# A change to a kernel

A Trainium2 kernel in raw Bass. Each change is traced through the code before it is run; then its result is given, and at the end why.

## The inputs

From the reference program:

~~~python
kernel_name = 'mk_xattn_ffn_d1_seqx_r2_1772a6'
~~~

The reference program's inputs, by name, type and shape:

~~~text
x: float32 [4, 2048, 512]
ctx_1024: float32 [4, 154, 512]
L0_xattn_Wq: float32 [1024, 512]
L0_xattn_Wk: float32 [512, 512]
L0_xattn_Wv: float32 [256, 512]
L0_xattn_Wo: float32 [512, 512]
L0_xattn_lam: float32 []
L0_xattn_g: float32 [512]
L0_ffn_ln1_g: float32 [512]
L0_ffn_ln1_b: float32 [512]
L0_ffn_w1: float32 [2048, 512]
L0_ffn_b1: float32 [2048]
L0_ffn_ln2_g: float32 [2048]
L0_ffn_ln2_b: float32 [2048]
L0_ffn_w2: float32 [512, 2048]
L0_ffn_b2: float32 [512]
~~~

## The kernel

This version passes the check below. Parts that the changes do not touch are left out, as marked.

~~~python
import math
from contextlib import ExitStack
import concourse.bass as bass
from concourse import mybir
F32 = mybir.dt.float32
F16 = mybir.dt.float16
ALU = mybir.AluOpType
ACT = mybir.ActivationFunctionType
AX = mybir.AxisListType
P = 128
D = 512
KD = D // P
BATCH, T, S = 4, 2048, 154
H, KV, DH = 16, 8, 32
HID = 2048
JH = HID // P
TB = 512
TT = TB // P
NBLK = BATCH * T // TB
BLK_PER_BATCH = T // TB
UNITS = 2 * H
KUNITS = 2 * KV
QM = UNITS * DH // P
# ... lines 24 to 29 left out
WSCALE = 256.0
ASCALE = 16.0
EPS = 1e-5
LAMBDA_INIT = 0.8 - 0.6 * math.exp(-0.3 * 12)
UPB = 3
TBLK = -(-UNITS // UPB)
# ... lines 36 to 44 stand in the diff
    eng.wait_ge(sem, c * per + k)
def build(nc, x, ctx, wq, wk, wv, wo, lam, g, ln1_g, ln1_b, w1, b1, ln2_g, ln2_b, w2, b2, out):
    x_blk = x.rearrange("b t d -> (b t) d").rearrange("(c s p) d -> c p s d", s=TT, p=P)
    out_blk = out.rearrange("b t d -> (b t) d").rearrange("(c s p) d -> c p s d", s=TT, p=P)
    k_store = nc.dram_tensor("k_store", (BATCH, STKM, KUNITS, SPAD), F16, kind="Internal").ap()
    v_store = nc.dram_tensor("v_store", (BATCH, P, KV * DH + QM // 2 * P), F32, kind="Internal").ap()
    VM = KV * DH
    with ExitStack() as es:
        def sb(name, shape, dt):
            return es.enter_context(nc.sbuf_tensor(name, shape, dt))
        def sem(name):
            return es.enter_context(nc.semaphore(name))
        ps = es.enter_context(nc.psum_tensor("ps", [P, 8, 512], F32))
        B_SREST, B_Q, B_O, B_L = 4, 5, 6, 7
        B_H = 4
        wqT_hi, wqT_lo = sb("wqT_hi", [P, KD, 2 * H * DH], F16), sb("wqT_lo", [P, KD, 2 * H * DH], F16)
        woT_hi, woT_lo = sb("woT_hi", [P, KD, D], F16), sb("woT_lo", [P, KD, D], F16)
# ... lines 62 to 65 left out
        neglam = sb("neglam", [P, 1], F32)
# ... lines 67 to 75 left out
        g2_row, out_const = sb("g2_row", [P, D], F32), sb("out_const", [P, D], F32)
# ... lines 77 to 91 left out
        def part(words):
            cut[0] += words
            assert cut[0] <= 2 * HID * D // P
            return arena[:, cut[0] - words:cut[0]]
        x_in = part(TT * D).rearrange("p (s d) -> p s d", s=TT)
        x_res = part(TT * D).rearrange("p (s d) -> p s d", s=TT)
        xhat = part(TT * D).rearrange("p (s d) -> p s d", s=TT)
        probs_words = 2 * 5 * TB
        probs_raw = part(probs_words)
        probs = probs_raw.rearrange("p (b n t) -> p b n t", b=2, n=5)
        gelu_t = probs_raw[:, 0:2 * TB].rearrange("p (b t) -> p b t", b=2)
        gsq_t = probs_raw[:, 2 * TB:4 * TB].rearrange("p (b t) -> p b t", b=2)
# ... lines 104 to 115 stand in the diff
        k16 = rows16[:].rearrange("p e k t -> p (e k t)")[:, 0:2 * BATCH * SPAD].rearrange(
            "p (e b s) -> p e b s", e=2, b=BATCH)
        vec_rows = sq_acc[0:NV, 0:P]
        v_new = attn_raw[:, 4 * TB:4 * TB + VM + QM // 2 * P]
        b2_bcast = q16[:].rearrange("p a b t -> p (a b t)").bitcast(F32)[:, 0:2 * D].rearrange("p (e d) -> p e d", e=2)
        krows = k_att[0:2]
        ln2_16 = sb("ln2_16", [P, 2, 2, JH], F16)
# ... lines 123 to 133 left out
        scale_g, shift_g = sb("scale_g", [P, TT], F32), sb("shift_g", [P, TT], F32)
        s_ident0, s_ident, s_consts = sem("ident_zero"), sem("ident_ready"), sem("consts_ready")
        s_vec, s_vect, s_vecc = sem("vectors_loaded"), sem("vectors_transposed"), sem("vectors_copied")
        s_w1, s_w2 = sem("w1_loaded"), sem("w2_loaded")
        s_stage = [sem(f"stage_loaded{n}") for n in range(NSTG)]
        s_tile, s_tile_hi, s_tile_out = sem("tile_transposed"), sem("tile_hi"), sem("tile_out")
        s_gcol = sem("g_scaled")
        s_kv, s_k_hi, s_k_lo = sem("kv_product"), sem("k_hi"), sem("k_lo")
        s_kst, s_vst, s_vnew = sem("k_stored"), sem("v_stored"), sem("v_new")
        s_krows, s_v0 = sem("key_rows"), sem("v_cleared")
        s_abs, s_abssum, s_scale = sem("abs_summed"), sem("abs_total"), sem("scale_step")
        s_sign, s_tern, s_ternT = sem("sign_ready"), sem("ternary_ready"), sem("ternary_transposed")
        s_ternC = [sem("ternary_copied_even"), sem("ternary_copied_odd")]
        s_b1ln, s_l2, s_lnb, s_lnrow, s_bias, s_rows = (sem(n) for n in (
            "b1ln_split", "ln2_split", "ln2_spread", "ln2_product", "bias_ready", "rows_ready"))
        s_xin, s_xres, s_kmax, s_katt, s_vatt = (sem(n) for n in (
            "x_in_loaded", "x_res_loaded", "k_max_loaded", "k_att_loaded", "v_att_loaded"))
        s_st1, s_ag1, s_var1, s_rstd1, s_xhat1 = (sem(n) for n in (
            "ln1_stats", "ln1_aggr", "ln1_var", "ln1_rstd", "ln1_rows"))
        s_xt, s_xt_hi, s_xt_lo = sem("x_transposed"), sem("x_hi"), sem("x_lo")
        s_q, s_q_hi, s_q_lo = sem("q_product"), sem("q_hi"), sem("q_lo")
        s_pair_seen = sem("q_pair_seen")
# ... lines 156 to 163 stand in the diff
            "out_projected", "mid_ready", "ln2_stats", "ln2_aggr", "ln2_var", "ln2_rstd", "ln2_rows"))
        s_ht, s_ht_hi, s_ht_lo = sem("h_transposed"), sem("h_hi"), sem("h_lo")
        s_f1, s_gelu, s_gsq, s_gg_hi, s_gg_lo, s_acc = (sem(n) for n in (
            "hidden", "gelu", "gelu_square", "gelu_hi", "gelu_lo", "gelu_summed"))
        s_f2, s_sums, s_gln, s_rstd4, s_const, s_out, s_stored = (sem(n) for n in (
            "ffn_out", "gelu_sums", "gelu_ln_step", "gelu_rstd", "const_added", "out_ready", "out_stored"))
        s_gstep, s_gscaled, s_shift = sem("gelu_ln_small_step"), sem("gelu_ln_scaled"), sem("shift_added")
# ... lines 171 to 192 left out
        def _(sp):
# ... lines 194 to 229 left out
            def load_x_in(c):
                wait(sp, s_xhat1, c, TT, 0)
                sp.dma_start(x_in, x_blk[c]).then_inc(s_xin, 16)
            def load_x_res(c):
                wait(sp, s_stored, c, 16 * TT, 0)
                sp.dma_start(x_res, x_blk[c]).then_inc(s_xres, 16)
            def stack_queries(c, n, before):
                if before is None:
                    wait(sp, s_q_lo, c, QM, n + 1)
                else:
                    wait(sp, s_q_lo, c, QM, n + 1)
                    sp.sem_inc(s_pair_seen, 1)
                    wait(sp, s_s, before, 2 * QM, 2 * n + 2)
                for i in range(UPT):
                    for c3, e in enumerate((0, 1, 0)):
                        sp.dma_start(stack[DH * c3:DH * c3 + DH, UPT * ORDER[n] + i, :],
                                     q16[DH * i:DH * i + DH, n % 2, e, :]).then_inc(s_qst[n % 2], 16)
            def stack_maxima(c):
                wait(sp, s_nmc, c, 1, 1)
# ... lines 249 to 251 left out
            def store(c):
                for tt in range(TT):
                    wait(sp, s_out, c, TT, tt + 1)
                    sp.dma_start(out_blk[c][:, tt, :], x_res[:, tt, :]).then_inc(s_stored, 16)
            def iteration(i, ahead, ahead2):
                if ahead:
                    b = batch_of(i + 1)
                    load_k_max(i + 1, b)
# ... lines 260 to 269 stand in the diff
            setup()
            sp.wait_ge(s_tern, NTERN)
            sp.wait_ge(s_rows, 2)
# ... lines 273 to 281 stand in the diff
                iteration(i, True, True)
            iteration(NBLK - 2, True, False)
            iteration(NBLK - 1, False, False)
            sp.wait_ge(s_stored, NBLK * 16 * TT)
        @block.gpsimd
        def _(pool):
# ... lines 288 to 291 left out
                                   pattern=[[-1, P]], channel_multiplier=1).then_inc(s_ident, 1)
                pool.memset(neghalf[:], -0.5).then_inc(s_ident, 1)
                pool.wait_ge(s_ident, 2)
# ... lines 295 to 306 stand in the diff
                wait(pool, s_xhat2, c, TT, TT)
                for tt in range(TT):
                    ins = pool.tensor_tensor(x_res[:, tt, :], x_res[:, tt, :], out_const[:], ALU.add)
                ins.then_inc(s_const, 1)
            def sum_gelu(c, j):
                wait(pool, s_gsq, c, JH, j + 1)
                if j == 1:
                    wait(pool, s_sums, c, 1, 0)
                    for e, src in ((0, gelu_t), (1, gsq_t)):
                        ins = pool.tensor_tensor(acc[:, e, :], src[:, 0, :], src[:, 1, :], ALU.add)
                else:
                    wait(pool, s_acc, c, JH - 1, j - 1)
# ... lines 319 to 342 stand in the diff
                act.wait_ge(s_gcol, 1)
                for n, (_, rows, kind, at) in enumerate(tiles):
                    act.wait_ge(s_tile, n + 1)
                    bank = ps[:, n % 4, :].rearrange("p (k r) -> p k r", k=KD)
                    if kind == "ctx":
                        b, r = at
                        act.copy(ctxT[:, :, b, r:r + rows], bank[:, :, 0:rows]).then_inc(s_tile_hi, 1)
                    elif kind in ("wk", "wv"):
                        dst = wkT if kind == "wk" else wvT
                        act.copy(dst[:, :, at * P:(at + 1) * P], bank).then_inc(s_tile_hi, 1)
                    elif kind == "wq":
                        act.mul(wqT_hi[:, :, at * P:(at + 1) * P], bank, WSCALE).then_inc(s_tile_hi, 1)
# ... lines 355 to 359 left out
                for n, (m, pair) in enumerate(KGRP):
# ... lines 361 to 364 left out
                        act.wait_ge(s_v0, 1)
                    src = ps[:, n % 4, 0:2 * S].rearrange("p (b s) -> p b s", b=2)
                    act.copy(k16[:, 0, 2 * pair:2 * pair + 2, 0:S], src).then_inc(s_k_hi, 1)
# ... lines 368 to 382 stand in the diff
                if gi >= 2:
                    wait(act, s_pv, c, QM, gi - 1)
                act.activation(probs[:, buf, 0:2, :], ps[:, 0:2, :], ACT.Exp).then_inc(s_p, 1)
                wait(act, s_s, c, 2 * QM, 2 * gi + 2)
                act.activation(probs[:, buf, 2:5, :], ps[:, 2:5, :], ACT.Exp).then_inc(s_p, 1)
            def attn_hi(c, mp):
                wait(act, s_att, c, KD, mp + 1)
                act.mul(attn16[:, 0, mp, :], attn[:, mp % 2, :], ASCALE).then_inc(s_att_hi, 1)
                if mp >= 2:
                    wait(act, s_sqsum, c, KD - 1, mp - 1)
                act.activation(attn_sq[:, mp % 2, :], attn[:, mp % 2, :], ACT.Square).then_inc(s_sq, 1)
            def h_hi(c):
                wait(act, s_ht, c, 1, 1)
# ... lines 396 to 398 left out
            def gelu(c, j):
                wait(act, s_f1, c, JH, j + 1)
                if j >= 2:
                    wait(act, s_acc, c, JH - 1, max(1, j - 2))
                    wait(act, s_gg_lo, c, JH, j - 1)
                act.activation(gelu_t[:, j % 2, :], ps[:, B_H + j % 2, :], ACT.Gelu, bias=bias1[:, j:j + 1],
                               scale=wstep[:, 0:1]).then_inc(s_gelu, 1)
                wait(act, s_gelu, c, JH, j + 1)
                if j >= 3:
                    wait(act, s_f2, c, JH, j - 2)
# ... lines 409 to 437 stand in the diff
                dve.memset(ones[:], 1.0)
                dve.memset(ones_rest[:], 0.0)
                dve.memset(krows, MSCALE)
# ... lines 441 to 454 left out
                dve.tensor_scalar(neglam[:], neglam[:], -1.0, None, ALU.mult).then_inc(s_gcol, 1)
                for n, (_, rows, kind, at) in enumerate(tiles):
                    bank = ps[:, n % 4, :].rearrange("p (k r) -> p k r", k=KD)
                    if kind == "wq":
                        dve.wait_ge(s_tile_hi, n + 1)
                        cols = slice(at * P, (at + 1) * P)
                        dve.scalar_tensor_tensor(wqT_lo[:, :, cols], bank, WSCALE, wqT_hi[:, :, cols],
                                                 ALU.mult, ALU.subtract).then_inc(s_tile_out, 1)
                    elif kind == "wo":
                        dve.wait_ge(s_tile_hi, n + 1)
                        cols = slice(at * P, (at + 1) * P)
# ... lines 466 to 534 left out
                dve.scalar_tensor_tensor(out_const[:], ps[:, 1, :], wstep[:, 1:2], out_const[:], ALU.mult,
                                         ALU.add).then_inc(s_rows, 1)
                dve.wait_ge(s_bias, 1)
                dve.tensor_copy(b2_bcast[:, 0, 0:2 * JH], ps[:, 3, 0:2 * JH]).then_inc(s_bias, 1)
                parts = b2_bcast[:, 0, 0:2 * JH].rearrange("p (j e) -> p j e", e=2)
                dve.wait_ge(s_bias, 2)
                dve.tensor_tensor(b2_bcast[:, 1, 0:JH], parts[:, :, 0], parts[:, :, 1], ALU.add).then_inc(s_bias, 1)
                dve.wait_ge(s_bias, 3)
                dve.scalar_tensor_tensor(bias1, b2_bcast[:, 1, 0:JH], wstep[:, 0:1], bias1, ALU.mult,
                                         ALU.add).then_inc(s_bias, 1)
            def ln1_stats(c):
# ... lines 546 to 555 left out
                dve.tensor_scalar(var[:, 0, :], mv[:, 0, :, 1], EPS, None, ALU.add).then_inc(s_var1, 1)
            def ln1_rows(c, transposed):
                wait(dve, s_rstd1, c, 1, 1)
                if transposed:
                    wait(dve, *transposed)
# ... lines 561 to 576 stand in the diff
                wait(dve, s_t, c, NT, tb + 1)
                dve.tensor_reduce(negmax[:, tt, u0:u1],
                                  ps[:, B_O + tb % 2, 0:(u1 - u0) * S].rearrange("p (u s) -> p u s", s=S),
                                  AX.X, ALU.max, negate=True).then_inc(s_tmax, 1)
            def split_maxima(c):
                wait(dve, s_tmax, c, NT, NT)
                wait(dve, s_nmt, c, 1, 0)
                dve.tensor_scalar(negmax16[:, :, 0, :], negmax[:], 1.0 / MSCALE, None, ALU.mult).then_inc(s_nmhi, 1)
                wait(dve, s_nmhi, c, 1, 1)
                dve.scalar_tensor_tensor(negmax16[:, :, 1, :], negmax[:], 1.0 / MSCALE, negmax16[:, :, 0, :],
                                         ALU.mult, ALU.subtract).then_inc(s_nmlo, 1)
            def copy_maxima(c):
                wait(dve, s_nmt, c, 1, 1)
                wait(dve, s_nmst, c, 32, 0)
# ... lines 591 to 608 stand in the diff
                                         ALU.mult, ALU.subtract).then_inc(s_att_lo, 1)
            def mid_rows(c):
                wait(dve, s_rms, c, 1, 1)
                dve.tensor_scalar(var[:, 1, :], ps[:, B_Q, 0:TT], 1.0 / D, EPS, ALU.mult, ALU.add).then_inc(s_var2, 1)
                wait(dve, s_rstd2, c, 1, 1)
                dve.tensor_scalar(rms_scale[:], rstd[:, 1, :], (1.0 - LAMBDA_INIT) / (ASCALE * WSCALE), None,
                                  ALU.mult).then_inc(s_rsc, 1)
                wait(dve, s_rsc, c, 1, 1)
                wait(dve, s_xres, c, 16, 16)
                for tt in range(TT):
                    wait(dve, s_wo, c, TT, tt + 1)
                    dve.scalar_tensor_tensor(x_res[:, tt, :], ps[:, tt, :], rms_scale[:, tt:tt + 1], x_res[:, tt, :],
                                             ALU.mult, ALU.add).then_inc(s_mid, 1)
                    wait(dve, s_mid, c, TT, tt + 1)
                    dve.bn_stats(stats[:, 1, tt, :], x_res[:, tt, :]).then_inc(s_st2, 1)
# ... lines 624 to 629 left out
                dve.tensor_scalar(var[:, 2, :], mv[:, 1, :, 1], 1.0 + EPS, EPS * EPS, ALU.mult, ALU.add).then_inc(s_var3, 1)
                wait(dve, s_rstd3, c, 1, 1)
                for tt in range(TT):
                    dve.tensor_scalar(xhat[:, tt, :], x_res[:, tt, :], mv[:, 1, tt, 0:1], rstd[:, 2, tt:tt + 1],
                                      ALU.subtract, ALU.mult).then_inc(s_xhat2, 1)
            def h_lo(c):
                for k in range(KD):
                    wait(dve, s_ht_hi, c, KD, k + 1)
                    dve.scalar_tensor_tensor(rows16[:, 1, k, :], ps[:, B_H + k, :], g1_col[:, k:k + 1],
                                             rows16[:, 0, k, :], ALU.mult, ALU.subtract).then_inc(s_ht_lo, 1)
            def gelu_lo(c, j):
                wait(dve, s_gg_hi, c, JH, j + 1)
                dve.scalar_tensor_tensor(gg16[:, j % 3, 1, :], gelu_t[:, j % 2, :], g2_col[:, j:j + 1],
                                         gg16[:, j % 3, 0, :], ALU.mult, ALU.subtract).then_inc(s_gg_lo, 1)
            def finish(c):
                G = 4
                wait(dve, s_sums, c, 1, 1)
                dve.tensor_scalar(mean_g[:], ps[:, B_H, 0:TT], 1.0 / HID, None, ALU.mult).then_inc(s_gstep, 1)
                wait(dve, s_gstep, c, G, 1)
                dve.tensor_tensor(meansq_g[:], mean_g[:], mean_g[:], ALU.mult).then_inc(s_gstep, 1)
                wait(dve, s_gstep, c, G, 2)
                dve.scalar_tensor_tensor(var_g[:], ps[:, B_H, TT:2 * TT], 1.0 / HID, meansq_g[:], ALU.mult,
                                         ALU.subtract).then_inc(s_gstep, 1)
                wait(dve, s_gstep, c, G, 3)
                dve.tensor_scalar(var[:, 3, :], var_g[:], EPS, None, ALU.add).then_inc(s_gln, 1)
                wait(dve, s_rstd4, c, 1, 1)
# ... lines 656 to 713 stand in the diff
            iteration(NBLK - 2, True, False)
            iteration(NBLK - 1, False, False)
        @block.tensor
        def _(pe):
            def setup():
# ... lines 719 to 763 left out
                for half in range(2):
                    pe.wait_ge(s_ternC[half], NTERN // 2)
# ... lines 766 to 781 left out
                pe.wait_ge(s_rows, 2)
            def split_product(dst, w_hi, w_lo, r_hi, r_lo, first, last):
# ... lines 784 to 794 stand in the diff
                    ins.then_inc(s_xt, 1)
# ... lines 796 to 806 stand in the diff
                if tb == 0:
                    for half in range(2):
                        wait(pe, s_qst[half], c, QDMA * QM // 2, QDMA * QM // 2)
                    wait(pe, s_kmax, c, 16, 16)
                if tb >= 2:
                    wait(pe, s_tmax, c, NT, tb - 1)
                for w, u in enumerate(range(UPB * b, min(UPB * b + UPB, UNITS))):
                    ins = pe.matmul(ps[:, B_O + tb % 2, w * S:(w + 1) * S], stack[0:STK, u, tt * P:(tt + 1) * P],
                                    k_max[0:STK, key_unit(u), 0:S], start=True, stop=True)
                ins.then_inc(s_t, 1)
            def transpose_maxima(c):
                wait(pe, s_nmlo, c, 1, 1)
                for tt in range(TT):
                    ins = pe.transpose(ps[:, B_O, 0:TB // 2].bitcast(F16)[:, tt * P:(tt + 1) * P],
                                       negmax16[:, tt, :, :].rearrange("p e u -> p (e u)"), ident16[:])
                ins.then_inc(s_nmt, 1)
            def scores(c, gi):
# ... lines 824 to 830 stand in the diff
                    u = UPT * ORDER[gi] + i
                    ins = pe.matmul(ps[:, i, :], k_att[0:STKM, key_unit(u), 0:P], stack[0:STKM, u, :], start=True, stop=True)
                    if i == 1:
                        ins.then_inc(s_s, 1)
                for i in range(UPT):
                    u = UPT * ORDER[gi] + i
                    ins = pe.matmul(ps[DH * i:DH * i + DH, B_SREST, :], k_att[0:STKM, key_unit(u), P:SPAD],
                                    stack[0:STKM, u, :], start=True, stop=True)
                ins.then_inc(s_s, 1)
            def values(c, gi):
                m, buf = ORDER[gi] % (QM // 2), gi % 2
# ... lines 842 to 849 stand in the diff
                              start=True, stop=False)
                pe.matmul(ps[:, B_O, :], v_att[:, VM + m * P:VM + (m + 1) * P], probs[:, buf, 4, :], start=False, stop=True)
                for i in range(UPT):
                    pe.matmul(ps[DH * i:DH * i + DH, B_L, :], ones[:, 0:DH], probs[:, buf, i, :], start=True, stop=False)
                pe.matmul(ps[:, B_L, :], ones_rest[:], probs[:, buf, 4, :], start=False, stop=True).then_inc(s_pv, 1)
# ... lines 855 to 873 stand in the diff
                        ins = pe.transpose(ps[:, B_H + k, tt * P:(tt + 1) * P], xhat[:, tt, k * P:(k + 1) * P], ident[:])
                ins.then_inc(s_ht, 1)
            def hidden(c, j):
                if j == 0:
                    wait(pe, s_ht_lo, c, KD, KD)
                if j >= 2:
                    wait(pe, s_gelu, c, JH, j - 1)
# ... lines 881 to 885 left out
            def ffn_out(c, j):
                wait(pe, s_gg_lo, c, JH, j + 1)
                for tt in range(TT):
                    for e in range(2):
                        ins = pe.matmul(ps[:, tt, :], gg16[:, j % 3, e, tt * P:(tt + 1) * P], w2T[:, j, :],
                                        start=(j == 0 and e == 0), stop=(j == JH - 1 and e == 1))
                ins.then_inc(s_f2, 1)
            def gelu_sums(c):
                wait(pe, s_acc, c, JH - 1, JH - 1)
                for e in range(2):
                    for tt in range(TT):
# ... lines 897 to 940 stand in the diff
        "L0_ffn_b2"]
def kernel(**inputs):
# ... lines 943 to 956 left out
~~~

## The check

Each version is built for the chip and then run in the instruction-level simulator with its race detector on. The run must end, and the outputs must be finite and agree with the reference within bounds. A version can fail by a data race, a semaphore race, a deadlock, NaN or inf, wrong values, a read of memory that it has not written, or a refusal by the build. The simulator fills memory that was never written with NaN and refuses most reads of bytes that still belong to an earlier tile.

## Change 1, to the kernel above

~~~diff
--- before.py
+++ after.py
@@ -36,9 +36,17 @@
 NT = TT * TBLK
 TSTEP = 4
 ORDER = [m for p in range(QM // 2) for m in (p, p + QM // 2)]
+STEPS = [(w[0], int(w[1])) for w in (
+    "q0 s0 q1 s1 v0 s2 v1 s3 v2 q2 a0 s4 v3 s5 v4 q3 a1 s6 v5 s7 v6 q4 a2 v7 q5 q6 a3").split()]
+TFIRST = 1
+LN1_STEP = 9
+TLAST = TFIRST + -(-NT // TSTEP) - 1
 QDMA = 3 * UPT * 16
 def key_unit(u):
     return u // H * KV + (u % H) // (H // KV)
+def maxima_beside(j):
+    first = TSTEP * (j - TFIRST)
+    return list(range(max(first, 0), max(min(first + TSTEP, NT), 0)))
 def wait(eng, sem, c, per, k):
     if isinstance(c, int) and c * per + k <= 0:
         return
@@ -104,12 +112,14 @@
         gg16 = probs_raw[:, 4 * TB:7 * TB].bitcast(F16).rearrange("p (b e t) -> p b e t", b=3, e=2)
         acc = probs_raw[:, 7 * TB:9 * TB].rearrange("p (e t) -> p e t", e=2)
         attn16 = part(KD * TB).bitcast(F16).rearrange("p (e k t) -> p e k t", e=2, k=KD)
+        q32 = part(2 * TB).rearrange("p (b t) -> p b t", b=2)
+        xrows16 = part(KD * TB).bitcast(F16).rearrange("p (e k t) -> p e k t", e=2, k=KD)
         rows16 = sb("rows16", [P, 2, KD, TB], F16)
         q16 = sb("q16", [P, 2, 2, TB], F16)
-        attn_raw = sb("attn_raw", [P, 7 * TB], F32)
+        attn_raw = sb("attn_raw", [P, 9 * TB], F32)
         attn = attn_raw[:, 0:2 * TB].rearrange("p (b t) -> p b t", b=2)
         attn_sq = attn_raw[:, 2 * TB:4 * TB].rearrange("p (b t) -> p b t", b=2)
-        inv_l, first, second = (attn_raw[:, n * TB:(n + 1) * TB] for n in (4, 5, 6))
+        o_first, l_first, cross_a, cross_b, l_prod = (attn_raw[:, n * TB:(n + 1) * TB] for n in range(4, 9))
         sq_acc = sb("sq_acc", [P, TB], F32)
         signs = attn_raw[:, 0:3 * TB].bitcast(F16).rearrange("p (n e t) -> p n e t", n=3, e=2)
         tern = attn_raw[:, 3 * TB:4 * TB].bitcast(F16).rearrange("p (n t) -> p n t", n=2)
@@ -156,8 +166,9 @@
         s_qst = [sem("q_stacked0"), sem("q_stacked1")]
         s_t, s_tmax, s_nmhi, s_nmlo, s_nmt, s_nmc, s_nmst = (sem(n) for n in (
             "row_scores", "row_max", "negmax_hi", "negmax_lo", "negmax_transposed", "negmax_copied", "negmax_stacked"))
-        s_s, s_p, s_pv, s_inv, s_ol, s_sec, s_att = (sem(n) for n in (
-            "scores", "probs", "values_done", "inverse_sum", "sums_read", "second_ready", "attn_ready"))
+        s_s, s_p, s_pv, s_ol1, s_ol2, s_inv, s_att = (sem(n) for n in (
+            "scores", "probs", "values_done", "first_copied", "second_read", "inverse_sum", "attn_ready"))
+        s_q32, s_y, s_diff = sem("q_copied"), sem("ffn_out_read"), sem("attn_unscaled")
         s_att_hi, s_att_lo, s_sq, s_sqsum = sem("attn_hi"), sem("attn_lo"), sem("attn_square"), sem("attn_square_sum")
         s_rms, s_var2, s_rstd2, s_rsc = sem("rms_sum"), sem("rms_var"), sem("rms_rstd"), sem("rms_scaled")
         s_wo, s_mid, s_st2, s_ag2, s_var3, s_rstd3, s_xhat2 = (sem(n) for n in (
@@ -260,10 +271,11 @@
                 if ahead2:
                     load_x_in(i + 2)
                 if ahead:
-                    for n in range(QM):
+                    for n in range(QM - 1):
                         stack_queries(i + 1, n, i)
                 load_x_res(i)
                 if ahead:
+                    stack_queries(i + 1, QM - 1, i)
                     load_kv_att(i + 1, b)
                     stack_maxima(i + 1)
                 store(i)
@@ -273,9 +285,9 @@
             load_x_in(0)
             load_k_max(0, 0)
             load_kv_att(0, 0)
+            load_x_in(1)
             for n in range(QM):
                 stack_queries(0, n, None)
-            load_x_in(1)
             stack_maxima(0)
             iteration(0, True, True)
             with sp.Fori(1, NBLK - 2) as i:
@@ -295,12 +307,18 @@
             def power(slot, ready, done, c):
                 wait(pool, ready, c, 1, 1)
                 pool.tensor_tensor(rstd[:, slot, :], var[:, slot, :], neghalf[:], ALU.pow).then_inc(done, 1)
-            def sum_squares(c):
-                wait(pool, s_sq, c, KD, 2)
-                wait(pool, s_rms, c, 1, 0)
-                pool.tensor_tensor(sq_acc[:], attn_sq[:, 0, :], attn_sq[:, 1, :], ALU.add).then_inc(s_sqsum, 1)
-                for mp in range(2, KD):
-                    wait(pool, s_sq, c, KD, mp + 1)
+            def q_lo(c, n):
+                wait(pool, s_q_hi, c, QM, n + 1)
+                pool.tensor_tensor(q16[:, n % 2, 1, :], q32[:, n % 2, :], q16[:, n % 2, 0, :],
+                                   ALU.subtract).then_inc(s_q_lo, 1)
+            def sum_squares(c, mp):
+                if mp == 0:
+                    return
+                wait(pool, s_sq, c, KD, mp + 1)
+                if mp == 1:
+                    wait(pool, s_rms, c, 1, 0)
+                    pool.tensor_tensor(sq_acc[:], attn_sq[:, 0, :], attn_sq[:, 1, :], ALU.add).then_inc(s_sqsum, 1)
+                else:
                     wait(pool, s_sqsum, c, KD - 1, mp - 1)
                     pool.tensor_tensor(sq_acc[:], sq_acc[:], attn_sq[:, mp % 2, :], ALU.add).then_inc(s_sqsum, 1)
             def add_constant(c):
@@ -319,24 +337,32 @@
                     for e, src in ((0, gelu_t), (1, gsq_t)):
                         ins = pool.tensor_tensor(acc[:, e, :], acc[:, e, :], src[:, j % 2, :], ALU.add)
                 ins.then_inc(s_acc, 1)
-            def iteration(i, ahead2):
-                sum_squares(i)
+            def iteration(i, ahead, ahead2):
+                for what, n in STEPS:
+                    if what == "q" and ahead:
+                        q_lo(i + 1, n)
+                    elif what == "a":
+                        sum_squares(i, n)
+                if ahead:
+                    q_lo(i + 1, QM - 1)
                 power(1, s_var2, s_rstd2, i)
                 power(2, s_var3, s_rstd3, i)
                 add_constant(i)
                 for j in range(1, JH):
                     sum_gelu(i, j)
-                    if j == 13 and ahead2:
+                    if j == LN1_STEP and ahead2:
                         power(0, s_var1, s_rstd1, i + 2)
                 power(3, s_gln, s_rstd4, i)
             setup()
             power(0, s_var1, s_rstd1, 0)
+            for n in range(QM):
+                q_lo(0, n)
             power(0, s_var1, s_rstd1, 1)
-            iteration(0, True)
+            iteration(0, True, True)
             with pool.Fori(1, NBLK - 2) as i:
-                iteration(i, True)
-            iteration(NBLK - 2, False)
-            iteration(NBLK - 1, False)
+                iteration(i, True, True)
+            iteration(NBLK - 2, True, False)
+            iteration(NBLK - 1, False, False)
         @block.scalar
         def _(act):
             def setup():
@@ -368,15 +394,24 @@
                 for n in range(1, NTERN, 2):
                     act.wait_ge(s_ternT, n + 1)
                     ternary_out(act.copy, n).then_inc(s_ternC[1], 1)
-            def x_hi(c):
-                for tt in range(TT):
+            def x_hi(c, half):
+                for tt in (2 * half, 2 * half + 1):
                     wait(act, s_xt, c, TT, tt + 1)
-                    act.copy(rows16[:, 0, :, tt * P:(tt + 1) * P],
+                    act.copy(xrows16[:, 0, :, tt * P:(tt + 1) * P],
                              ps[:, B_O + tt % 2, :].rearrange("p (k t) -> p k t", k=KD)).then_inc(s_xt_hi, 1)
             def q_hi(c, n):
                 wait(act, s_q, c, QM, n + 1)
                 wait(act, s_qst[n % 2], c, QDMA * QM // 2, QDMA * (n // 2))
-                act.mul(q16[:, n % 2, 0, :], ps[:, B_Q, :], 1.0 / WSCALE).then_inc(s_q_hi, 1)
+                act.mul(q32[:, n % 2, :], ps[:, B_Q, :], 1.0 / WSCALE).then_inc(s_q32, 1)
+                wait(act, s_q32, c, QM, n + 1)
+                act.copy(q16[:, n % 2, 0, :], q32[:, n % 2, :]).then_inc(s_q_hi, 1)
+            def copy_first(c, gi):
+                if gi % 2:
+                    return
+                wait(act, s_pv, c, QM, gi + 1)
+                wait(act, s_ol2, c, KD, gi // 2)
+                act.copy(o_first, ps[:, B_O, :])
+                act.copy(l_first, ps[:, B_L, :]).then_inc(s_ol1, 1)
             def exponentials(c, gi):
                 buf = gi % 2
                 wait(act, s_s, c, 2 * QM, 2 * gi + 1)
@@ -409,29 +444,35 @@
                 act.activation(gg16[:, j % 3, 0, :], gelu_t[:, j % 2, :], ACT.Identity,
                                scale=g2_col[:, j:j + 1]).then_inc(s_gg_hi, 1)
                 act.activation(gsq_t[:, j % 2, :], gelu_t[:, j % 2, :], ACT.Square).then_inc(s_gsq, 1)
-            def iteration(i, ahead):
+            def iteration(i, ahead, ahead2):
+                for what, n in STEPS:
+                    if what == "q" and ahead:
+                        q_hi(i + 1, n)
+                    elif what == "s":
+                        exponentials(i, n)
+                    elif what == "v":
+                        copy_first(i, n)
+                    elif what == "a":
+                        attn_hi(i, n)
                 if ahead:
-                    x_hi(i + 1)
-                    q_hi(i + 1, 0)
-                for gi in range(QM):
-                    exponentials(i, gi)
-                    if gi >= 3 and gi % 2 == 1:
-                        attn_hi(i, (gi - 3) // 2)
-                    if ahead and gi + 1 < QM:
-                        q_hi(i + 1, gi + 1)
-                attn_hi(i, KD - 1)
+                    q_hi(i + 1, QM - 1)
                 h_hi(i)
                 for j in range(JH):
                     gelu(i, j)
+                    if ahead2 and j >= JH - 2:
+                        x_hi(i + 2, j - JH + 2)
             setup()
-            x_hi(0)
+            x_hi(0, 0)
+            x_hi(0, 1)
             for n in range(QM):
                 q_hi(0, n)
-            iteration(0, True)
+            x_hi(1, 0)
+            x_hi(1, 1)
+            iteration(0, True, True)
             with act.Fori(1, NBLK - 2) as i:
-                iteration(i, True)
-            iteration(NBLK - 2, True)
-            iteration(NBLK - 1, False)
+                iteration(i, True, True)
+            iteration(NBLK - 2, True, False)
+            iteration(NBLK - 1, False, False)
         @block.vector
         def _(dve):
             def setup():
@@ -561,16 +602,12 @@
                 for tt in range(TT):
                     dve.tensor_scalar(xhat[:, tt, :], x_in[:, tt, :], mv[:, 0, tt, 0:1], rstd[:, 0, tt:tt + 1],
                                       ALU.subtract, ALU.mult).then_inc(s_xhat1, 1)
-            def x_lo(c):
-                for tt in range(TT):
+            def x_lo(c, half):
+                for tt in (2 * half, 2 * half + 1):
                     wait(dve, s_xt_hi, c, TT, tt + 1)
                     cols = slice(tt * P, (tt + 1) * P)
-                    dve.tensor_tensor(rows16[:, 1, :, cols], ps[:, B_O + tt % 2, :].rearrange("p (k t) -> p k t", k=KD),
-                                      rows16[:, 0, :, cols], ALU.subtract).then_inc(s_xt_lo, 1)
-            def q_lo(c, n):
-                wait(dve, s_q_hi, c, QM, n + 1)
-                dve.scalar_tensor_tensor(q16[:, n % 2, 1, :], ps[:, B_Q, :], 1.0 / WSCALE, q16[:, n % 2, 0, :],
-                                         ALU.mult, ALU.subtract).then_inc(s_q_lo, 1)
+                    dve.tensor_tensor(xrows16[:, 1, :, cols], ps[:, B_O + tt % 2, :].rearrange("p (k t) -> p k t", k=KD),
+                                      xrows16[:, 0, :, cols], ALU.subtract).then_inc(s_xt_lo, 1)
             def row_max(c, tb):
                 tt, b = divmod(tb, TBLK)
                 u0, u1 = UPB * b, min(UPB * b + UPB, UNITS)
@@ -591,18 +628,21 @@
                 dve.tensor_copy(negmaxT[:], ps[0:2 * UNITS, B_O, 0:TB // 2].bitcast(F16)).then_inc(s_nmc, 1)
             def normalise(c, gi):
                 mp = gi // 2
+                if gi % 2 == 0:
+                    return
+                wait(dve, s_ol1, c, KD, mp + 1)
                 wait(dve, s_pv, c, QM, gi + 1)
-                dve.reciprocal(inv_l, ps[:, B_L, :]).then_inc(s_inv, 1)
-                wait(dve, s_inv, c, QM, gi + 1)
-                if gi % 2 == 0:
-                    dve.tensor_tensor(first, ps[:, B_O, :], inv_l, ALU.mult).then_inc(s_ol, 1)
-                    return
-                dve.tensor_tensor(second, ps[:, B_O, :], inv_l, ALU.mult).then_inc(s_ol, 1)
-                wait(dve, s_ol, c, QM, gi + 1)
+                wait(dve, s_att, c, KD, mp)
+                dve.tensor_tensor(l_prod, ps[:, B_L, :], l_first, ALU.mult)
+                dve.tensor_tensor(cross_a, ps[:, B_L, :], o_first, ALU.mult)
+                dve.tensor_tensor(cross_b, ps[:, B_O, :], l_first, ALU.mult).then_inc(s_ol2, 1)
+                wait(dve, s_ol2, c, KD, mp + 1)
+                dve.scalar_tensor_tensor(cross_a, cross_b, neglam[:, 0:1], cross_a, ALU.mult, ALU.add).then_inc(s_diff, 1)
+                dve.reciprocal(l_prod, l_prod).then_inc(s_inv, 1)
+                wait(dve, s_inv, c, KD, mp + 1)
                 if mp >= 2:
                     wait(dve, s_sq, c, KD, mp - 1)
-                dve.scalar_tensor_tensor(attn[:, mp % 2, :], second, neglam[:, 0:1], first, ALU.mult,
-                                         ALU.add).then_inc(s_att, 1)
+                dve.tensor_tensor(attn[:, mp % 2, :], cross_a, l_prod, ALU.mult).then_inc(s_att, 1)
             def attn_lo(c, mp):
                 wait(dve, s_att_hi, c, KD, mp + 1)
                 dve.scalar_tensor_tensor(attn16[:, 1, mp, :], attn[:, mp % 2, :], ASCALE, attn16[:, 0, mp, :],
@@ -656,58 +696,55 @@
                 dve.tensor_scalar(scale_g[:], rstd[:, 3, :], wstep[:, 1:2], None, ALU.mult).then_inc(s_gstep, 1)
                 wait(dve, s_gstep, c, G, 4)
                 dve.scalar_tensor_tensor(shift_g[:], mean_g[:], -1.0, scale_g[:], ALU.mult, ALU.mult).then_inc(s_gscaled, 1)
+                wait(dve, s_const, c, 1, 1)
+                wait(dve, s_f2, c, JH, JH)
+                for tt in range(TT):
+                    dve.scalar_tensor_tensor(x_res[:, tt, :], ps[:, tt, :], scale_g[:, tt:tt + 1], x_res[:, tt, :],
+                                             ALU.mult, ALU.add).then_inc(s_y, 1)
                 wait(dve, s_gscaled, c, 1, 1)
-                wait(dve, s_const, c, 1, 1)
-                for tt in range(TT):
-                    ins = dve.scalar_tensor_tensor(x_res[:, tt, :], g2_row[:], shift_g[:, tt:tt + 1], x_res[:, tt, :],
-                                                   ALU.mult, ALU.add)
-                ins.then_inc(s_shift, 1)
-                wait(dve, s_shift, c, 1, 1)
-                wait(dve, s_f2, c, JH, JH)
-                for tt in range(TT):
-                    dve.scalar_tensor_tensor(x_res[:, tt, :], ps[:, tt, :], scale_g[:, tt:tt + 1], x_res[:, tt, :],
+                for tt in range(TT):
+                    wait(dve, s_y, c, TT, tt + 1)
+                    dve.scalar_tensor_tensor(x_res[:, tt, :], g2_row[:], shift_g[:, tt:tt + 1], x_res[:, tt, :],
                                              ALU.mult, ALU.add).then_inc(s_out, 1)
             def iteration(i, ahead, ahead2):
-                if ahead:
-                    x_lo(i + 1)
-                    q_lo(i + 1, 0)
-                for gi in range(QM):
-                    if gi >= 3 and gi % 2 == 1:
-                        attn_lo(i, (gi - 3) // 2)
-                    if ahead and gi + 1 < QM:
-                        q_lo(i + 1, gi + 1)
-                    if gi >= 1:
-                        normalise(i, gi - 1)
-                normalise(i, QM - 1)
-                attn_lo(i, KD - 1)
+                for what, n in STEPS:
+                    if what == "v":
+                        normalise(i, n)
+                    elif what == "a":
+                        attn_lo(i, n)
                 mid_rows(i)
                 h_lo(i)
                 for j in range(JH):
-                    if ahead:
-                        for tb in range(TSTEP * j, min(TSTEP * (j + 1), NT)):
-                            row_max(i + 1, tb)
-                        if TSTEP * j >= NT > TSTEP * (j - 1):
-                            split_maxima(i + 1)
-                        if TSTEP * (j - 1) >= NT > TSTEP * (j - 2):
-                            copy_maxima(i + 1)
+                    beside = maxima_beside(j) if ahead else []
+                    for tb in beside[:TSTEP // 2]:
+                        row_max(i + 1, tb)
                     gelu_lo(i, j)
-                    if ahead2 and j == 13:
+                    for tb in beside[TSTEP // 2:]:
+                        row_max(i + 1, tb)
+                    if ahead and j == TLAST:
+                        split_maxima(i + 1)
+                    if ahead and j == TLAST + 1:
+                        copy_maxima(i + 1)
+                    if ahead2 and j == LN1_STEP:
                         ln1_stats(i + 2)
-                if ahead2:
-                    ln1_rows(i + 2, (s_ht, i, 1, 1))
+                    if ahead2 and j == LN1_STEP + 3:
+                        ln1_rows(i + 2, (s_ht, i, 1, 1))
+                    if ahead2 and j >= JH - 2:
+                        x_lo(i + 2, j - JH + 2)
                 finish(i)
             setup()
             ln1_stats(0)
             ln1_rows(0, None)
-            x_lo(0)
-            for n in range(QM):
-                q_lo(0, n)
+            x_lo(0, 0)
+            x_lo(0, 1)
             ln1_stats(1)
             ln1_rows(1, (s_xt, 0, TT, TT))
             for tb in range(NT):
                 row_max(0, tb)
             split_maxima(0)
             copy_maxima(0)
+            x_lo(1, 0)
+            x_lo(1, 1)
             iteration(0, True, True)
             with dve.Fori(1, NBLK - 2) as i:
                 iteration(i, True, True)
@@ -784,11 +821,11 @@
                 pe.matmul(dst, w_hi, r_hi, start=first, stop=False)
                 pe.matmul(dst, w_hi, r_lo, start=False, stop=False)
                 return pe.matmul(dst, w_lo, r_hi, start=False, stop=last)
-            def x_transposes(c):
-                wait(pe, s_nmc, c, 1, 0)
-                for tt in range(TT):
+            def x_transposes(c, half):
+                wait(pe, s_nmc, c - 1, 1, 0)
+                for tt in (2 * half, 2 * half + 1):
                     wait(pe, s_xhat1, c, TT, tt + 1)
-                    if tt >= 2:
+                    if half:
                         wait(pe, s_xt_lo, c, TT, tt - 1)
                     for k in range(KD):
                         ins = pe.transpose(ps[:, B_O + tt % 2, k * P:(k + 1) * P], xhat[:, tt, k * P:(k + 1) * P], ident[:])
@@ -796,11 +833,11 @@
             def queries(c, n):
                 m = ORDER[n]
                 wait(pe, s_xt_lo, c, TT, TT)
-                wait(pe, s_q_lo, c, QM, n)
+                wait(pe, s_q32, c, QM, n)
                 for k in range(KD):
                     cols = slice(m * P, (m + 1) * P)
-                    ins = split_product(ps[:, B_Q, :], wqT_hi[:, k, cols], wqT_lo[:, k, cols], rows16[:, 0, k, :],
-                                        rows16[:, 1, k, :], k == 0, k == KD - 1)
+                    ins = split_product(ps[:, B_Q, :], wqT_hi[:, k, cols], wqT_lo[:, k, cols], xrows16[:, 0, k, :],
+                                        xrows16[:, 1, k, :], k == 0, k == KD - 1)
                 ins.then_inc(s_q, 1)
             def row_scores(c, tb):
                 tt, b = divmod(tb, TBLK)
@@ -824,7 +861,7 @@
                 if gi == 0:
                     wait(pe, s_nmst, c, 32, 32)
                     wait(pe, s_katt, c, 16, 16)
-                    wait(pe, s_out, c, TT, 0)
+                    wait(pe, s_y, c, TT, 0)
                 else:
                     wait(pe, s_p, c, 2 * QM, 2 * gi)
                 for i in range(UPT):
@@ -842,8 +879,10 @@
                 wait(pe, s_p, c, 2 * QM, 2 * gi + 2)
                 if gi == 0:
                     wait(pe, s_vatt, c, 16, 16)
+                elif gi % 2:
+                    wait(pe, s_ol1, c, KD, gi // 2 + 1)
                 else:
-                    wait(pe, s_ol, c, QM, gi)
+                    wait(pe, s_ol2, c, KD, gi // 2)
                 for i in range(UPT):
                     kv = (UPT * m + i) // (H // KV)
                     pe.matmul(ps[DH * i:DH * i + DH, B_O, :], v_att[:, kv * DH:(kv + 1) * DH], probs[:, buf, i, :],
@@ -855,19 +894,20 @@
             def rms_sums(c, ahead):
                 wait(pe, s_sqsum, c, KD - 1, KD - 1)
                 if ahead:
-                    wait(pe, s_q_lo, c + 1, QM, QM)
+                    wait(pe, s_q32, c + 1, QM, QM - 1)
                 for tt in range(TT):
                     ins = pe.matmul(ps[:, B_Q, tt:tt + 1], sq_acc[:, tt * P:(tt + 1) * P], ones[:, 0:1], start=True, stop=True)
                 ins.then_inc(s_rms, 1)
-            def out_projection(c):
+            def out_projection(c, tt):
                 wait(pe, s_att_lo, c, KD, KD)
-                for tt in range(TT):
-                    cols = slice(tt * P, (tt + 1) * P)
-                    for k in range(KD):
-                        ins = split_product(ps[:, tt, :], attn16[:, 0, k, cols], attn16[:, 1, k, cols], woT_hi[:, k, :],
-                                            woT_lo[:, k, :], k == 0, k == KD - 1)
-                    ins.then_inc(s_wo, 1)
-            def h_transposes(c):
+                cols = slice(tt * P, (tt + 1) * P)
+                for k in range(KD):
+                    ins = split_product(ps[:, tt, :], attn16[:, 0, k, cols], attn16[:, 1, k, cols], woT_hi[:, k, :],
+                                        woT_lo[:, k, :], k == 0, k == KD - 1)
+                ins.then_inc(s_wo, 1)
+            def h_transposes(c, ahead):
+                if ahead:
+                    wait(pe, s_q32, c + 1, QM, QM)
                 for tt in range(TT):
                     wait(pe, s_xhat2, c, TT, tt + 1)
                     for k in range(KD):
@@ -897,44 +937,53 @@
                         ins = pe.matmul(ps[:, B_H, e * TT + tt:e * TT + tt + 1], acc[:, e, tt * P:(tt + 1) * P],
                                         ones[:, 0:1], start=True, stop=True)
                 ins.then_inc(s_sums, 1)
-            def iteration(i, ahead):
+            def iteration(i, ahead, ahead2):
+                for what, n in STEPS:
+                    if what == "q" and ahead:
+                        queries(i + 1, n)
+                    elif what == "s":
+                        scores(i, n)
+                    elif what == "v":
+                        values(i, n)
+                out_projection(i, 0)
+                rms_sums(i, ahead)
+                for tt in range(1, TT):
+                    out_projection(i, tt)
                 if ahead:
-                    x_transposes(i + 1)
-                    queries(i + 1, 0)
-                for gi in range(QM):
-                    scores(i, gi)
-                    if ahead and gi + 1 < QM:
-                        queries(i + 1, gi + 1)
-                    if gi >= 1:
-                        values(i, gi - 1)
-                values(i, QM - 1)
-                rms_sums(i, ahead)
-                out_projection(i)
-                h_transposes(i)
+                    wait(pe, s_var2, i, 1, 1)
+                    queries(i + 1, QM - 1)
+                h_transposes(i, ahead)
                 for j in range(JH):
+                    beside = maxima_beside(j) if ahead else []
                     hidden(i, j)
-                    if ahead:
-                        for tb in range(TSTEP * j, min(TSTEP * (j + 1), NT)):
-                            row_scores(i + 1, tb)
-                        if TSTEP * (j - 1) >= NT > TSTEP * (j - 2):
-                            transpose_maxima(i + 1)
+                    for tb in beside[:TSTEP // 2]:
+                        row_scores(i + 1, tb)
                     if j >= 2:
                         ffn_out(i, j - 2)
+                    for tb in beside[TSTEP // 2:]:
+                        row_scores(i + 1, tb)
+                    if ahead and j == TLAST + 1:
+                        transpose_maxima(i + 1)
+                    if ahead2 and j >= JH - 2:
+                        x_transposes(i + 2, j - JH + 2)
                 ffn_out(i, JH - 2)
+                gelu_sums(i)
                 ffn_out(i, JH - 1)
-                gelu_sums(i)
             setup()
-            x_transposes(0)
+            x_transposes(0, 0)
+            x_transposes(0, 1)
             for n in range(QM):
                 queries(0, n)
             for tb in range(NT):
                 row_scores(0, tb)
             transpose_maxima(0)
-            iteration(0, True)
+            x_transposes(1, 0)
+            x_transposes(1, 1)
+            iteration(0, True, True)
             with pe.Fori(1, NBLK - 2) as i:
-                iteration(i, True)
-            iteration(NBLK - 2, True)
-            iteration(NBLK - 1, False)
+                iteration(i, True, True)
+            iteration(NBLK - 2, True, False)
+            iteration(NBLK - 1, False, False)
     return nc
 _INS = ["x", "ctx_1024", "L0_xattn_Wq", "L0_xattn_Wk", "L0_xattn_Wv", "L0_xattn_Wo", "L0_xattn_lam", "L0_xattn_g",
         "L0_ffn_ln1_g", "L0_ffn_ln1_b", "L0_ffn_w1", "L0_ffn_b1", "L0_ffn_ln2_g", "L0_ffn_ln2_b", "L0_ffn_w2",
~~~

### Trace

1. The hunks, in order.
 - Constants: `STEPS`, `TFIRST=1`, `LN1_STEP=9`, `TLAST`, `maxima_beside`.
 - Buffers: `q32` and `xrows16` are cut from the arena; `attn_raw` grows from 7*TB to 9*TB and is recut.
 - Semaphores: `s_ol1`, `s_ol2`, `s_q32`, `s_y`, `s_diff` come in; `s_ol` and `s_sec` go.
 - SP: the last query stack moves behind `load_x_res`; `load_x_in(1)` moves ahead.
 - GpSimd: `q_lo` moves here; `sum_squares` is split by pair.
 - ScalarE: `x_hi` by halves into `xrows16`; `q_hi` through `q32`; `copy_first` reads banks 6 and 7.
 - VectorE: `x_lo` by halves, new `normalise`, new order in `finish`, new schedule.
 - TensorE: `x_transposes` by halves with a changed `s_nmc` wait, queries on `s_q32`, split out projection, new schedule. The prologue gains `x_transposes(1, ...)`.

2. Numbers: QM = 8, KD = TT = 4, TBLK = 11, NT = 44, NBLK = 16. TLAST = 1 + 11 - 1 = 11. `maxima_beside(0)` gives max(-4,0)=0 up to max(0,0)=0, so it is empty. `maxima_beside(1)` is 0..3, j = 6 gives 20..23, j = 11 gives 40..43, and j = 12 is empty. All 44 are covered once, identically on PE and DVE.

3. Does the arena hold the new parts? In words: x_in, x_res and xhat 3*2048 = 6144, probs 5120 gives 11264, attn16 2048 gives 13312, q32 1024 gives 14336, xrows16 2048 gives 16384. The assert allows 2*2048*512/128 = 16384, so it closes exactly. The new tail may overlay setup weights, but the first write is `x_hi(0,0)`. That waits for `s_xt`, after PE's setup waits on `s_ternC` for both halves and `s_rows`.

4. `attn_raw`: slices 4 to 8 end at 9*TB. `v_new` takes 768 words from 4*TB and belongs to setup. Growth is 4 KiB per partition; the full sum cannot be formed from the printed lines.

5. Is `q32` rewritten while GpSimd reads it? `q_hi(c,n)` waits for `s_qst[n % 2]` at QDMA*(n//2). Those stacks waited for `s_q_lo` of n-2, which is GpSimd's read. For n = 0 of block c the base c*QDMA*4 covers the whole previous block. GpSimd reads only SBUF here, so its lack of PSUM access does not matter. The ScalarE copy from `q32` waits on `s_q32`. Closed.

6. Bank 5: `queries` waits `s_q32` n, the drain of the previous product. `rms_sums` waits `QM - 1` = 7, and query 7 waits for `s_var2`, whose instruction reads the sums. `h_transposes` then waits for 8. No overlap.

7. `normalise` for odd gi: `values(gi odd)` waits `s_ol1` at gi//2+1, after ScalarE copied banks 6 and 7. `values(gi even > 0)` waits `s_ol2` at gi//2, after DVE's three reads. `copy_first` waits for `s_ol2` gi//2 before overwriting `o_first`; the increment sits on the last of the three reads in a FIFO engine. The in-place reciprocal follows the `s_ol2` wait, and the final multiply follows `s_inv`, which comes after `s_diff`'s instruction. Each VectorE instruction has at most one PSUM input. Closed.

8. Could the schedule deadlock? Query 7 waits for `s_var2`, which needs `s_rms`, issued by PE before it. GpSimd's `q_lo(i+1,7)` precedes `power(1)`, but `s_var2` does not depend on that power. SP loads `x_res` before waiting on query 7's stack. In the prologue `load_x_in(1)` needs only `s_xhat1` = 4. No cycle appears.

9. `xrows16` reuse: `x_hi(i+2)` at j = 14, 15 waits for `s_xt`, and PE issues those transposes after query 7 of i+1. `scores(c,0)` waits for `s_y` before banks 0..4, after `finish` read both the sums and the outputs. Closed.

10. The changed wait: `wait(pe, s_nmc, c - 1, 1, 0)`. Bank 6 is read last for a block's maxima by `copy_maxima`: `dve.tensor_copy(negmaxT[:], ps[0:2 * UNITS, B_O, 0:TB // 2].bitcast(F16)).then_inc(s_nmc, 1)`. Before `x_transposes(i+2, 0)`, that read must be finished for block i+1, which makes the count i+2. The new wait asks for i+1 only, one block short. Does something else close it?

11. Steady state: at j = 12 DVE issues `copy_maxima(i + 1)` and then `ln1_rows(i + 2, ...)`. PE at j = 14 waits for `s_xhat1` of block i+2, incremented by later DVE instructions. The Trainium skill's PSUM page states that VectorE's queue is strict FIFO, and its VectorE page that the next op does not start until the pipe empties. The earlier PSUM read is therefore finished. For c = 2 to 15 this substitute order covers the short wait.

12. Prologue, c = 1: PE runs `transpose_maxima(0)` and then `x_transposes(1, 0)`. The first wait has c - 1 = 0, an int, and 0*1+0 <= 0 returns without emitting anything. The next wait is `s_xhat1` at 4+1 = 5. DVE runs `ln1_rows(1, (s_xt, 0, TT, TT))` before `row_max(0, tb)`, so 5 was reached before block 0's maxima were taken. `if half:` is false, so no `s_xt_lo` wait stands here.

13. The pair is then: PE writes `ps[:, B_O + 0, k * P:(k + 1) * P]`, k = 0..3, the whole of bank 6. DVE reads bank 6, partitions 0 to 63, first 256 words, in `copy_maxima(0)`, which starts only after `s_nmt` = 1 from PE's maxima transpose. PE's next instruction after that increment is the bank 6 write. `s_nmlo`, waited for in `transpose_maxima`, comes before the copy on DVE and so does not cover it.

14. Could a later wait save it? `x_transposes(1, 1)` waits for `s_xt_lo` at 4+1, produced after `copy_maxima(0)` on DVE, but that guards only the second half. The first half has already written. Bank 7 at tt = 1 is safe, since `s_nmlo` follows all 44 row maxima.

15. Forecast: the first fault met is in the prologue. TensorE's write of bank 6 and VectorE's read of the block 0 maxima overlap in bytes and quadrants, and no semaphore orders them. The Trainium skill's PSUM page calls such overlap an unarbitrated collision that the kernel must guard against. The absence of an ordering edge is independent of timing, so the race detector should report it before outputs are compared, even though the copy might also pick up overwritten maxima.

Verdict before the run: it fails with a data race (chance of passing: 4 in 100).

### Result

The version produced NaN or inf.

~~~text
NonfiniteError: ps has 578 nan elements, 1.763916015625%
~~~

## Why change 1 failed

Another version passed the same check. Against the failing version:

~~~diff
--- before.py
+++ after.py
@@ -822,7 +822,7 @@
                 pe.matmul(dst, w_hi, r_lo, start=False, stop=False)
                 return pe.matmul(dst, w_lo, r_hi, start=False, stop=last)
             def x_transposes(c, half):
-                wait(pe, s_nmc, c - 1, 1, 0)
+                wait(pe, s_nmc, c, 1, 0)
                 for tt in (2 * half, 2 * half + 1):
                     wait(pe, s_xhat1, c, TT, tt + 1)
                     if half:
~~~

The prologue of PE runs `transpose_maxima(0)` and then `x_transposes(1, 0)`. With c = 1 the changed line `wait(pe, s_nmc, c - 1, 1, 0)` gives `0 * 1 + 0 <= 0`, so `wait` returns without emitting anything. `s_xhat1` = 5 was already reached, because `ln1_rows(1, ...)` stands before the row maxima on DVE. PE therefore writes fp32 `xhat` transposes over bank 6, while `copy_maxima(0)` must still read `ps[0:2 * UNITS, B_O, 0:TB // 2].bitcast(F16)` after `s_nmt`.

That operand is 64 x 512 = 32768 fp16 elements, and 578 / 32768 = 1.763916015625%, the figure in the message. The pair is not named, so this match makes the copy the likely reader. The low halves of fp32 words, taken as fp16, have all-ones exponents in roughly one case in 32, about 512 of 16384 low halves, which is near 578.

Hunk 1 restores `wait(pe, s_nmc, c, 1, 0)`: for c = 1 PE waits for one copy. This cures the fault. The deciding rule comes from the code: no semaphore orders the overwrite after the read. A chip would be harmed too (not run): the maxima are overwritten, or, by the Trainium skill's PSUM page, a TensorE write meeting a VectorE read in one bank and quadrant raises `PSUM_COLLISION`.

The trace in hindsight. Steps 10 to 14 found the cause; step 15 chose the wrong symptom. It said "the race detector should report it before outputs are compared" and left overwritten maxima as an afterthought. It assumed that the unordered pair is reported ahead of its values, and never worked out what values the overwritten words would give the copy. The printed code shows them: fp32 transposes over words read through `.bitcast(F16)`. PE has no unmet wait between its `s_nmt` increment and the bank 6 write (`s_xhat1` is already reached), while DVE must first wait for that increment, so the copy could well meet those words. Fp32 low halves readily form fp16 NaN, and the stated check lists "NaN or inf" among the failures.

Step 11 leaned on the pipe emptying between VectorE ops. The Trainium skill's VectorE page calls that gap no data-visibility fence and says an op that is not held starts earlier. Queue order alone gives the completion claimed there, since PE waits for `s_xhat1`, incremented by later DVE instructions. The restored wait covers those blocks directly with count i+2.

To carry over. When a PSUM bank's reuse wait is shifted by one block, evaluate it at each prologue call, where an integer count of zero or less emits nothing. If the unprotected reader bitcasts fp32 words to fp16, expect NaN at that read as well as a race.
